# A change to a kernel

A Trainium2 kernel in raw Bass. Each change is traced through the code before it is run; then its result is given, and at the end why.

## The kernel

This version passes the check below. Parts that the changes do not touch are left out, as marked.

~~~python
from collections import namedtuple
from contextlib import ExitStack
import numpy as np
import concourse.bass as bass
from concourse import mybir
F32 = mybir.dt.float32
F32R = mybir.dt.float32r
BF16 = mybir.dt.bfloat16
I32 = mybir.dt.int32
I16 = mybir.dt.int16
U16 = mybir.dt.uint16
ALU = mybir.AluOpType
# ... lines 13 to 15 left out
P = 128
# ... lines 17 to 19 left out
def wait(eng, sem, value):
    if not isinstance(value, int) or value > 0:
        eng.wait_ge(sem, value)
# ... lines 23 to 95 left out
    def sb(self, name, shape, dt):
        return self.stack.enter_context(self.nc.sbuf_tensor(name, shape, dt))
# ... lines 98 to 109 left out
def prepare_weights(nc, T, bank, raw, loaded, count):
    with ExitStack() as stack:
        core = Core(nc, stack)
# ... lines 113 to 119 left out
        def _(act):
            act.wait_ge(loaded, 16 * count)
            nc.scalar.copy(T["gate_up"][0][:, :, :, :], raw["gu"][:, :, :, :]).then_inc(gu_hi, 1)
            nc.scalar.copy(T["wv"][0][:, :], raw["wv"][:, :]).then_inc(wv_hi, 1)
            for k in range(2):
                act.wait_ge(qk_turned, k + 1)
                nc.scalar.copy(T["wk"][0][:, 4 * k:4 * k + 4, :], bank[k][:, :].rearrange("p (j c) -> p j c", j=4)).then_inc(wk_hi, 1)
# ... lines 127 to 156 left out
        core = Core(nc, stack)
# ... lines 158 to 203 left out
        core = Core(nc, stack)
# ... lines 205 to 253 left out
def attention0(nc, dram, T, bank, later, loaded):
    NB = T["batches"]
    S = 77
    W = 4 * S
    ROWS = 103
    CHUNKS = (0, ROWS, W - ROWS)
    PIECES = []
    for c, first in enumerate(CHUNKS):
        for i in range(4):
            lo, hi = max(S * i, first + (c == 2)), min(S * i + S, first + ROWS)
# ... lines 264 to 267 left out
    with ExitStack() as stack:
        core = Core(nc, stack, clear=True)
# ... lines 270 to 281 left out
        flat = core.sb("a0_ctx_by_row", [ROWS, 4, 3 * D], F32)
        v = core.sb("a0_v_by_row", [ROWS, 4, 3, 4, 32], F32)
        own = core.sb("a0_own_head", [ROWS, 3, 1, 4], F32)
        owns = core.sb("a0_own_heads", [ROWS, 3, 4, 4], F32)
# ... lines 286 to 289 left out
        turnedP = core.sb("a0_turned_probs", [ROWS, 2, 4, 3 * P], F32)
# ... lines 291 to 301 left out
        turned = core.sem("a0_turned")
# ... lines 303 to 315 left out
        kept = core.sem("a0_turned_probs_kept")
        av_done = core.sem("a0_av_done")
# ... lines 318 to 325 left out
        def _(sp):
# ... lines 327 to 329 left out
            def load(b, k, first):
                if not first:
                    wait(sp, v_ready, b - 3)
                    wait(sp, ctx_stat_done, b - 3)
                    wait(sp, turned, b - 3)
# ... lines 335 to 363 left out
        def _(pool):
# ... lines 365 to 378 left out
            def values(t, k):
                pool.wait_ge(flat_in[k], 24 * (t - k) + 96)
                wait(pool, av_done, t - 3)
                nc.gpsimd.tensor_tensor(v[:, k, :, :, :].rearrange("s c g (i d) -> s (c g i) d", i=4),
                                        flat[:, k, :].rearrange("s (n d) -> s n d", d=8),
                                        owns[:, :, :, :].rearrange("s c g i -> s (c g i)").unsqueeze(2).to_broadcast([ROWS, 48, 8]), ALU.mult).then_inc(v_ready, 1)
# ... lines 385 to 388 left out
            def step(batch, k):
                n, t = batch(0), batch(1)
# ... lines 391 to 395 left out
                if t is not None:
                    values(t, (k + 1) % 4)
            by_head(0, 0)
            pool.wait_ge(owns_ready, 1)
            values(0, 0)
            pipelined_by_four(pool, NB, 3, step)
        @block.vector
        def _(dve):
# ... lines 404 to 411 left out
            def low_keys(t):
                dve.wait_ge(k_hi_ready, t + 1)
                dve.wait_ge(q_hi_ready, t + 1)
                wait(dve, kb_ready, 2 * t)
                nc.vector.tensor_tensor(k_lo[:, :], TURN[:, P:P + S], k_hi[:, :].bitcast(F32), ALU.subtract).then_inc(k_lo_ready, 1)
            def low_queries(t, p):
                dve.wait_ge(q_hi_ready, t + 1)
                wait(dve, masked, 4 * (t - 1))
                nc.vector.tensor_tensor(q_lo[:, p, :], TURN[:, 0:P], q_hi[:, p, :].bitcast(F32), ALU.subtract).then_inc(q_lo_ready, 1)
# ... lines 421 to 424 left out
            def invert(n, half, p):
                h = slice(8 * half, 8 * half + 8)
                dve.wait_ge(exp_done, 4 * n + 2 * half + 2)
                nc.vector.tensor_reduce(den[:, h], probs[:, p, h, :], AX.X, ALU.add).then_inc(den_done, 1)
                dve.wait_ge(den_done, 2 * n + half + 1)
                nc.vector.reciprocal(rden[:, h], den[:, h]).then_inc(rden_done, 1)
# ... lines 431 to 433 left out
            def statistics(b):
                dve.wait_ge(x_ready, b + 1)
                nc.vector.bn_stats(T["x_stats"][:, b, :], T["x"][:, b, :])
            def step(batch, k):
                done, n, t = batch(-3), batch(0), batch(1)
# ... lines 439 to 446 left out
                if t is not None:
                    low_keys(t)
                    low_queries(t, (k + 1) % 2)
                if done is not None:
                    statistics(done)
                if t is not None:
                    ctx_statistics(t, (k + 1) % 4)
                if n is not None:
                    invert(n, 0, k % 2)
                    if k == 3 and t is not None:
                        mask_rows(batch.group + 1)
                    invert(n, 1, k % 2)
            nc.vector.scalar_tensor_tensor(offset[:, :, :], T["mean"][:, :, :], -1.0, T["rstd"][:, :, :], ALU.mult, ALU.mult).then_inc(offset_ready, 1)
            mask_rows(0)
            low_keys(0)
            low_queries(0, 0)
            ctx_statistics(0, 0)
            for c, i, lo, hi, _ in PIECES:
                nc.vector.tensor_reduce(own[:, c, :, i:i + 1], T["ident"][0:ROWS, lo:hi].unsqueeze(1), AX.X, ALU.add).then_inc(own_ready, 1)
            dve.wait_ge(own_ready, len(PIECES))
            nc.vector.tensor_copy(owns[:, :, :, :], own[:, :, :, :].to_broadcast([ROWS, 3, 4, 4])).then_inc(owns_ready, 1)
            pipelined_by_four(dve, NB, 3, step)
        @block.scalar
        def _(act):
            nc.scalar.preload_act_table(ACT.Exp)
            act.wait_ge(zeroed, 4)
            def high_rows(t, p):
                act.wait_ge(turned, t + 1)
                wait(act, kb_ready, 2 * t)
                nc.scalar.copy(k_hi[:, :], TURN[:, P:P + S]).then_inc(k_hi_ready, 1)
                wait(act, masked, 4 * (t - 1))
                nc.scalar.copy(q_hi[:, p, :], TURN[:, 0:P]).then_inc(q_hi_ready, 1)
            def normal_rows(t):
                wait(act, turned, t)
                nc.scalar.activation(xn[:, :], T["x"][:, t, :], ACT.Identity, bias=offset[:, t, :], scale=T["rstd"][:, t, :]).then_inc(xn_ready, 1)
# ... lines 482 to 486 left out
            def keep_probs(m, g, p):
                act.wait_ge(probs_turned, 4 * m + g + 1)
                wait(act, av_done, m - 1)
                nc.scalar.copy(turnedP[:, p, g, :], PT[g % 2][0:ROWS, 0:3 * P]).then_inc(kept, 1)
            def keep_outputs(m):
                act.wait_ge(av_done, m + 1)
                wait(act, y_done, m)
                nc.scalar.copy(oT[:, :], AV[:, 0:128]).then_inc(oT_ready, 1)
            def step(batch, k):
                late, last, n, t, ahead = batch(-2), batch(-1), batch(0), batch(1), batch(2)
# ... lines 497 to 504 left out
                if ahead is not None:
                    normal_rows(ahead)
# ... lines 507 to 509 left out
                if late is not None:
                    keep_outputs(late)
            act.wait_ge(offset_ready, 1)
            normal_rows(0)
            high_rows(0, 0)
            normal_rows(1)
            pipelined_by_four(act, NB, 3, step)
        @block.tensor
        def _(pe):
            pe.wait_ge(zeroed, 4)
            def turn_rows(t, k):
                pe.wait_ge(xn_ready, t + 1)
                pe.wait_ge(ctx_in[k], 4 * (t - k) + 16)
                wait(pe, q_lo_ready, t)
                wait(pe, k_lo_ready, t)
                pe.transpose(TURN[:, 0:P], xn[:, :], T["ident"][:, :])
                pe.transpose(TURN[:, P:P + S], ctx[:, k, :], T["ident"][0:S, 0:S]).then_inc(turned, 1)
# ... lines 527 to 543 left out
            def turn_probs(m, g, p):
                pe.wait_ge(scaled, 2 * m + g // 2 + 1)
                wait(pe, kept, 4 * m + g - 1)
                row = probs[:, p, 4 * g:4 * g + 4, :].rearrange("p i s -> p (i s)")
                for c, first in enumerate(CHUNKS):
                    mm = pe.transpose(PT[g % 2][0:ROWS, c * P:(c + 1) * P], row[:, first:first + ROWS], T["ident"][:, :])
                mm.then_inc(probs_turned, 1)
            def weigh(m, half, k):
                if half == 0:
                    pe.wait_ge(kept, 4 * m + 4)
                    pe.wait_ge(v_ready, m + 1)
                    wait(pe, oT_ready, m)
                    wait(pe, x_ready, m)
                for c in ((0, 1), (2,))[half]:
                    for g in range(4):
                        mm = pe.matmul(AV[32 * g:32 * g + 32, 0:128], v[:, k, c, g, :],
                                       turnedP[:, k % 2, g, c * P:(c + 1) * P], start=(c == 0), stop=(c == 2))
                if half == 1:
                    mm.then_inc(av_done, 1)
# ... lines 563 to 566 left out
            def step(batch, k):
                done, late, last, n, t = batch(-3), batch(-2), batch(-1), batch(0), batch(1)
                if n is not None:
                    scores(n, k, batch.group)
# ... lines 571 to 575 left out
                if t is not None:
                    turn_rows(t, (k + 1) % 4)
# ... lines 578 to 580 left out
                if late is not None:
                    weigh(late, 0, (k + 2) % 4)
# ... lines 583 to 586 left out
                if late is not None:
                    weigh(late, 1, (k + 2) % 4)
# ... lines 589 to 592 left out
            turn_rows(0, 0)
# ... lines 594 to 685 left out
def ffn0(nc, T, bank):
    NB = T["batches"]
    NG = NB // 4
    with ExitStack() as stack:
        core = Core(nc, stack, clear=True)
# ... lines 691 to 725 left out
        def _(dve):
            dve.wait_ge(zeroed, 3)
            def add(b):
                dve.wait_ge(y_done, b + 1)
                rows = bass.ds(4 * b, 4)
                nc.vector.tensor_tensor(T["x"][:, rows, :], Y[:, :].rearrange("p (k c) -> p k c", k=4), T["x"][:, rows, :], ALU.add).then_inc(x_ready, 1)
            def statistics(b):
                dve.wait_ge(x_ready, b + 1)
                for k in range(4):
                    nc.vector.bn_stats(T["x_stats"][:, 4 * b + k, :], T["x"][:, 4 * b + k, :])
            def weigh(b, j, p):
                dve.wait_ge(hidden_done, 6 * b + j + 1)
                dve.wait_ge(spread_done, 4 * b + j - 1)
                nc.vector.tensor_tensor(hidden[:, p, j, :], SPREAD[j % 2][:, :], hidden[:, p, j, :], ALU.mult).then_inc(weighed_done, 1)
# ... lines 740 to 751 left out
            def step(late, b, n, t, p):
# ... lines 753 to 778 left out
                if b is not None:
                    hide(b, 3, p)
                    weigh(b, 2, p)
# ... lines 782 to 788 left out
                if b is not None:
                    hide(b, 4, p)
                    weigh(b, 3, p)
                if ahead:
                    choice.rank_groups(dve, base)
                if ended:
                    statistics(late - 1)
                if b is not None:
                    hide(b, 5, p)
                    weigh(b, 4, p)
                if rest:
                    choice.expert_weights(dve, at, base)
                if b is not None:
                    weigh(b, 5, p)
            pipelined_deep(dve, NG, step)
            add(NG - 1)
            statistics(NG - 1)
        @block.scalar
        def _(act):
            nc.scalar.preload_act_table(ACT.Silu)
            act.wait_ge(zeroed, 2)
            nc.scalar.copy(rows_r[0:48, :, :], T["expert_rows"][:, :, :]).then_inc(rows_ready, 1)
# ... lines 811 to 814 left out
            def step(late, b, n, t, p):
# ... lines 816 to 819 left out
                if n is not None:
                    if b is not None:
                        wait(act, up_done, 6 * b)
                    nc.scalar.copy(xT_hi[:, q, :], xT_all[:, n, :]).then_inc(hi_ready, 1)
                if b is not None:
                    activate(b, 2)
                if n is not None:
# ... lines 827 to 829 left out
                    nc.scalar.copy(combT[:, q, :], COMB[:, :]).then_inc(comb_hi_ready, 1)
# ... lines 831 to 875 left out
def score_all(nc, T, bank, xT_all, score, choice):
# ... lines 877 to 880 left out
    with ExitStack() as stack:
        core = Core(nc, stack, clear=True)
# ... lines 883 to 888 left out
        turned = core.sem("fr_turned")
# ... lines 890 to 900 left out
        def _(act):
            nc.scalar.preload_act_table(ACT.Sigmoid)
            def keep_weights(k):
                act.wait_ge(turn_done, k + 1)
                turned_weights = WEIGHTS[k][:, 0:384].rearrange("p (j c) -> p j c", j=3)
                if k == 2:
                    nc.scalar.copy(W["down"][:, :, :], turned_weights)
                    return
                nc.scalar.copy(weights[:, k, :, :], turned_weights).then_inc(weights_kept, 1)
                act.wait_ge(weights_kept, k + 1)
                nc.scalar.copy(W["gu"][0][:, k, :, :], weights[:, k, :, :]).then_inc(hi_ready, 1)
            for n in range(NG + 1):
                if n < NG:
                    act.wait_ge(turned, n + 1)
                    wait(act, logits_done, n - 1)
                    nc.scalar.copy(xT[:, n % 2, :], TURN[n % 2][:, :]).then_inc(xT_ready, 1)
                    nc.scalar.copy(xT_all[:, n, :], TURN[n % 2][:, :]).then_inc(xT_kept, 1)
# ... lines 918 to 925 left out
        def _(pe):
# ... lines 927 to 931 left out
            for n in range(NG + 1):
                if n < NG:
# ... lines 934 to 937 left out
                    mm.then_inc(turned, 1)
# ... lines 939 to 948 left out
        def _(dve):
# ... lines 950 to 971 left out
            for n in range(NG):
                wait(dve, turned, n - 1)
# ... lines 974 to 1015 left out
        step(PairedBatch(m // 4, m // 2 % 2, m % 2, n))
def pipelined_by_pairs(eng, n, behind, step):
    for m in range(4):
        step(PairedBatch(0, m // 2, m % 2, n))
    if n > 8:
        with eng.Fori(1, n // 4 - 1) as i:
            with eng.Fori(0, 2) as j:
                for k in range(2):
                    step(PairedBatch(i, j, k, None))
    for m in range(n - 4, n + behind):
        step(PairedBatch(m // 4, m // 2 % 2, m % 2, n))
def attention1(nc, dram, T, bank):
    NB = T["batches"]
    S = 77
    BLOCKS = ((0, P), (P, S))
    J = P + S
    W = J + 1
    with ExitStack() as stack:
        core = Core(nc, stack, clear=True)
        ctx = core.sb("a1_ctx", [S, 2, P], F32)
        xn = core.sb("a1_xn", [P, P], F32)
        cn = core.sb("a1_cn", [S, P], F32)
        kv = core.sb("a1_kv", [P, 2, 256], F32)
        kv_hi = core.sb("a1_kv_hi", [P, 2, 2, W], F32R)
        kv_lo = core.sb("a1_kv_lo", [P, 2, 2, W], F32R)
        q_hi = core.sb("a1_q_hi", [P, 9, 2, P], F32R)
        q_lo = core.sb("a1_q_lo", [P, 9, 2, P], F32R)
        k_hi = core.sb("a1_k_hi", [P, 9, 2, W], F32R)
        k_lo = core.sb("a1_k_lo", [P, 9, 2, W], F32R)
        v = core.sb("a1_v", [P, 2, 16, 64], F32)
        negmax = core.sb("a1_negmax", [P, 8, 2], F32)
# ... lines 1047 to 1053 stand in the diff
        cn_ready = core.sem("a1_cn_ready")
        xn_ready = core.sem("a1_xn_ready")
        turned = core.sem("a1_turned")
        kv_ready = core.sem("a1_kv_ready")
        kv_hi_ready = core.sem("a1_kv_hi_ready")
        kv_lo_ready = core.sem("a1_kv_lo_ready")
        v_done = core.sem("a1_v_done")
        v_kept = core.sem("a1_v_kept")
        q_done = core.sem("a1_q_done")
        q_hi_ready = core.sem("a1_q_hi_ready")
        q_lo_ready = core.sem("a1_q_lo_ready")
        k_done = core.sem("a1_k_done")
        k_hi_ready = core.sem("a1_k_hi_ready")
        k_lo_ready = core.sem("a1_k_lo_ready")
        scores_done = core.sem("a1_scores_done")
        max_done = core.sem("a1_max_done")
        exp_done = core.sem("a1_exp_done")
        rden_done = core.sem("a1_rden_done")
        scaled = core.sem("a1_probs_scaled")
        probs_turned = core.sem("a1_probs_turned")
        kept_by_act = core.sem("a1_turned_probs_kept_by_scalar")
        kept_by_dve = core.sem("a1_turned_probs_kept_by_vector")
        av_done = core.sem("a1_av_done")
        oT_ready = core.sem("a1_oT_ready")
        y_done = core.sem("a1_y_done")
# ... lines 1079 to 1085 stand in the diff
        FIRST_ROWS = (bank[3][:, 0:J], bank[4][:, 0:J], bank[5][:, 0:J])
        FIRST_KEYS = tuple(bank[k][:, 0:2 * W] for k in (2, 6, 7, 1, 2))
        FIRST_QUERIES = tuple(bank[k][:, 0:256] for k in (0, 3, 4, 5, 0))
        Y = NUM[:, 0:P]
        BY_ACT = (1, 3, 5, 7)
        def kept(eng, m, s):
            mine = [k for k in range(8) if (k in BY_ACT) == (s in BY_ACT)]
            wait(eng, kept_by_act if s in BY_ACT else kept_by_dve, len(mine) * m + mine.index(s) + 1)
        def unit(batch, d):
            n = batch(0)
            if n is None or (isinstance(n, int) and 4 * n + FIRST + d >= 4 * NB):
                return None
            ahead = 4 * batch.k + FIRST + d
            return 4 * n + FIRST + d, ahead % 8, batch.slot(ahead // 8 * 2 - batch.k)
        def place(c, odd):
            return 8 * odd if c == 0 else c
        def last_use(u, c):
            return u - c - 3 + c // 2 if c else u - 11
        def two(at):
            return at[:, :].rearrange("p (i j) -> p i j", i=2)
        block = stack.enter_context(nc.Block())
        @block.sync
        def _(sp):
            sp.dma_start(ctx[:, 0, :], dram["ctx"][0]).then_inc(ctx_in[0], 16)
            sp.dma_start(ctx[:, 1, :], dram["ctx"][1]).then_inc(ctx_in[1], 16)
            def park(b):
                sp.wait_ge(x_ready, b + 1)
                sp.dma_start(dram["x_parked"][b], T["x"][:, b, :]).then_inc(parked, 16)
            def load(b, k):
                sp.wait_ge(cn_ready, b - 1)
                sp.dma_start(ctx[:, k, :], dram["ctx"][b]).then_inc(ctx_in[k], 16)
            load(2, 0)
            load(3, 1)
            with sp.Fori(2, NB // 2) as pair:
                for k in range(2):
                    load(2 * pair + k, k)
                    park(2 * pair + k - 4)
            for b in range(NB - 4, NB):
                park(b)
            sp.wait_ge(parked, 16 * NB)
        @block.gpsimd
        def _(pool):
            nc.gpsimd.memset(kv[:, :, :], 0.0).then_inc(zeroed, 1)
            def scale(n, s):
                pool.wait_ge(rden_done, 8 * n + s + 1)
                nc.gpsimd.tensor_tensor(probs[:, s % 4, :, :], probs[:, s % 4, :, :],
                                        rden[:, 2 * s:2 * s + 2].unsqueeze(2).to_broadcast([P, 2, J]), ALU.mult).then_inc(scaled, 1)
            def step(batch):
                n = batch(0)
                if n is not None:
                    for s in range(8):
                        scale(n, s)
            pipelined_by_pairs(pool, NB, 1, step)
        @block.vector
        def _(dve):
            dve.wait_ge(zeroed, 1)
            def keep_max(n, d):
                dve.wait_ge(scores_done, 4 * n + d + 1)
                for e in range(2):
                    nc.vector.tensor_reduce(negmax[:, 2 * d:2 * d + 2, e], two(SCORES[d % 2][e])[:, :, 0:J],
                                            AX.X, ALU.max, negate=True).then_inc(max_done, 1)
            def invert(n, s):
                dve.wait_ge(exp_done, 8 * n + s + 1)
# ... lines 1149 to 1156 stand in the diff
                                        ALU.subtract, ALU.mult).then_inc(xn_ready, 1)
                wait(dve, ctx_in[p], t * 8 + 16 - 8 * p)
                nc.vector.tensor_scalar(cn[:, :], ctx[:, p, :], T["ctx_mean"][0:S, t, :], T["ctx_rstd"][0:S, t, :],
                                        ALU.subtract, ALU.mult).then_inc(cn_ready, 1)
            def scale_rows(t, p, source):
                dve.wait_ge(turned, t + 1)
                wait(dve, kv_hi_ready, t - 1)
                wait(dve, kv_lo_ready, t - 1)
                for k, (at, length) in enumerate(BLOCKS):
                    nc.vector.tensor_scalar(kv[:, p, at:at + length], source[:, at:at + length], T["ln_cols"][:, 2 * k:2 * k + 1],
                                            T["ln_cols"][:, 2 * k + 1:2 * k + 2], ALU.mult, ALU.add).then_inc(kv_ready, 1)
            def low_rows(t, pair, p):
                dve.wait_ge(kv_hi_ready, t + 1)
                wait(dve, v_done, 4 * (t - 3))
                nc.vector.tensor_tensor(kv_lo[:, pair, p, :], kv[:, p, 0:W], kv_hi[:, pair, p, :].bitcast(F32), ALU.subtract).then_inc(kv_lo_ready, 1)
            def low_queries(u, c, odd, source):
                at = place(c, odd)
                dve.wait_ge(q_hi_ready, u + 1)
                wait(dve, scores_done, last_use(u, c))
                nc.vector.tensor_tensor(q_lo[:, at, :, :], source.rearrange("p (b t) -> p b t", b=2),
                                        q_hi[:, at, :, :].bitcast(F32), ALU.subtract).then_inc(q_lo_ready, 1)
            def low_keys(u, c, odd, source):
                at = place(c, odd)
                dve.wait_ge(k_hi_ready, u + 1)
                wait(dve, scores_done, last_use(u, c))
                nc.vector.tensor_tensor(k_lo[:, at, :, :], source.rearrange("p (b j) -> p b j", b=2),
                                        k_hi[:, at, :, :].bitcast(F32), ALU.subtract).then_inc(k_lo_ready, 1)
            def add(b):
                dve.wait_ge(y_done, b + 1)
                nc.vector.tensor_tensor(T["x"][:, b, :], Y, T["x"][:, b, :], ALU.add).then_inc(x_ready, 1)
            def statistics(b):
                dve.wait_ge(x_ready, b + 1)
                nc.vector.bn_stats(T["x_stats"][:, b, :], T["x"][:, b, :])
                nc.vector.tensor_reduce(T["row_max"][:, b, :], T["x"][:, b, :], AX.X, ALU.max)
                nc.vector.tensor_reduce(T["row_min"][:, b, :], T["x"][:, b, :], AX.X, ALU.min)
            def step(batch):
                late, n, t = batch(-1), batch(0), batch(3)
                q = (batch.k + 3) % 2
                for d in range(4):
                    if n is not None:
                        keep_max(n, d)
                    if d == 0 and late is not None:
# ... lines 1199 to 1221 stand in the diff
            low_rows(0, 0, 0)
            scale_rows(1, 1, FIRST_ROWS[1])
            normal_rows(2, 0)
            low_rows(1, 0, 1)
            scale_rows(2, 0, FIRST_ROWS[2])
            low_rows(2, 1, 0)
            for c in range(FIRST):
                low_keys(c, c, 0, FIRST_KEYS[c])
                low_queries(c, c, 0, FIRST_QUERIES[c])
            pipelined_by_pairs(dve, NB, 1, step)
        @block.scalar
        def _(act):
            nc.scalar.preload_act_table(ACT.Exp)
            act.wait_ge(zeroed, 1)
            def exponential(n, s):
                act.wait_ge(max_done, 8 * n + 2 * (s // 2) + 2)
                wait(act, probs_turned, 8 * n + s - 3)
                for e in range(2):
                    h = 2 * s + e
                    x = nc.scalar.activation(probs[:, s % 4, e, :], two(SCORES[s // 2 % 2][e])[:, s % 2, 0:J], ACT.Exp,
                                             bias=negmax[:, s, e:e + 1], accum_out=den[:, h:h + 1])
# ... lines 1243 to 1250 stand in the diff
                    wait(act, y_done, m)
                nc.scalar.copy(oT[:, 4 * half:4 * half + 4, :], NUM[:, :].rearrange("p (k t) -> p k t", k=4)).then_inc(oT_ready, 1)
            def keep_values(n, j):
                half, k = divmod(j, 2)
                rows = BLOCKS[k][1]
                act.wait_ge(v_done, 4 * n + j + 1)
                if k == 0:
                    wait(act, av_done, 8 * n - 4 + 4 * half)
                nc.scalar.copy(v[0:rows, k, 8 * half:8 * half + 8, :],
                               VALUES[0:rows, :].rearrange("p (h d) -> p h d", h=8)).then_inc(v_kept, 1)
            def high_queries(u, c, odd, source):
                act.wait_ge(q_done, u + 1)
                wait(act, scores_done, last_use(u, c))
                nc.scalar.copy(q_hi[:, place(c, odd), :, :], source.rearrange("p (b t) -> p b t", b=2)).then_inc(q_hi_ready, 1)
            def high_keys(u, c, odd, source):
                act.wait_ge(k_done, u + 1)
                wait(act, scores_done, last_use(u, c))
                nc.scalar.copy(k_hi[:, place(c, odd), :, :], source.rearrange("p (b j) -> p b j", b=2)).then_inc(k_hi_ready, 1)
            def high_rows(t, pair, p):
                act.wait_ge(kv_ready, 2 * t + 2)
                wait(act, v_done, 4 * (t - 3))
                nc.scalar.copy(kv_hi[:, pair, p, :], kv[:, p, 0:W]).then_inc(kv_hi_ready, 1)
# ... lines 1273 to 1280 stand in the diff
                        keep_probs(late, 5 + 2 * d)
                    if d >= 2 and n is not None:
# ... lines 1283 to 1293 stand in the diff
            for t in range(3):
                high_rows(t, t // 2, t % 2)
            for c in range(FIRST):
                high_keys(c, c, 0, FIRST_KEYS[c])
                high_queries(c, c, 0, FIRST_QUERIES[c])
            pipelined_by_pairs(act, NB, 1, step)
        @block.tensor
        def _(pe):
            pe.wait_ge(zeroed, 1)
            def scores(n, batch, d):
                if batch.k == 0:
                    pe.wait_ge(q_lo_ready, 4 * n + 2 * d + 2)
                    pe.wait_ge(k_lo_ready, 4 * n + 2 * d + 2)
                wait(pe, exp_done, 8 * n + 2 * d - 2)
                for i in range(2):
                    at = place(2 * d + i, batch.slot(0))
                    for a, b in ((q_hi, k_hi), (q_hi, k_lo), (q_lo, k_hi)):
                        for e in range(2):
                            rows = slice(64 * e, 64 * e + 64)
                            mm = pe.matmul(two(SCORES[d % 2][e])[:, i, 0:W], a[rows, at, batch.k, :], b[rows, at, batch.k, :],
                                           start=(a is q_hi and b is k_hi), stop=(a is q_lo))
                mm.then_inc(scores_done, 1)
            def turn_probs(m, s):
                pe.wait_ge(scaled, 8 * m + s + 1)
                for k, (at, rows) in enumerate(BLOCKS):
                    for i in range(2):
                        mm = pe.transpose(TURNED[s % 2][0:rows, (2 * k + i) * P:(2 * k + i + 1) * P], probs[:, s % 4, i, at:at + rows], T["ident"][:, :])
                mm.then_inc(probs_turned, 1)
            def weigh(m, s):
                kept(pe, m, s)
                kept(pe, m, s + 1)
                if s == 0:
                    pe.wait_ge(v_kept, 4 * m + 2)
                    wait(pe, x_ready, m)
                if s == 4:
                    pe.wait_ge(v_kept, 4 * m + 4)
                    pe.wait_ge(oT_ready, 2 * m + 1)
                for u in (s, s + 1):
# ... lines 1332 to 1338 stand in the diff
                    kept(pe, n - 1, 6)
                else:
                    kept(pe, n, 2 * j - 2)
                half, block = divmod(j, 2)
                at, rows = BLOCKS[block]
                pair, p = batch.slot(0), batch.k
                w = slice(512 * half, 512 * half + 512)
                three_products(pe, VALUES[0:rows, :], (kv_hi[:, pair, p, at:at + rows], kv_lo[:, pair, p, at:at + rows]),
                               (T["wv"][0][:, w], T["wv"][1][:, w]), True, True).then_inc(v_done, 1)
            def queries(c, odd, to):
                three_products(pe, to, (T["wq"][0][:, c, :], T["wq"][1][:, c, :]),
                               (kv_hi[:, odd, :, 0:P], kv_lo[:, odd, :, 0:P]), True, True).then_inc(q_done, 1)
            def keys(c, odd, to):
                three_products(pe, to, (T["wk"][0][:, c, :], T["wk"][1][:, c, :]),
                               (kv_hi[:, odd, :, :], kv_lo[:, odd, :, :]), True, True).then_inc(k_done, 1)
            def turn_rows(t, to):
                pe.wait_ge(xn_ready, t + 1)
                pe.wait_ge(cn_ready, t + 1)
                pe.transpose(to[:, 0:P], xn[:, :], T["ident"][:, :])
                pe.transpose(to[:, P:J], cn[:, :], T["ident"][0:S, 0:S]).then_inc(turned, 1)
            def project(b):
                pe.wait_ge(oT_ready, 2 * b + 2)
                for k in range(8):
                    mm = pe.matmul(Y, oT[:, k, :], T["w_out1"][:, k, :], start=(k == 0), stop=(k == 7))
                mm.then_inc(y_done, 1)
# ... lines 1364 to 1380 stand in the diff
                    if n is None and d == 0:
                        pe.wait_ge(v_kept, 4 * late + 4)
                    if d == 0 and late is not None:
# ... lines 1384 to 1389 stand in the diff
                        if c == 0:
                            pe.wait_ge(kv_lo_ready, n + 4)
                        keys(c, odd, KEYS)
                        if d < 2:
                            kept(pe, n - 1, 5 + 2 * d)
                        else:
# ... lines 1396 to 1410 stand in the diff
                turn_rows(t, FIRST_ROWS[t])
            pe.wait_ge(kv_lo_ready, 2)
            pe.wait_ge(kv_ready, 6)
            for c in range(FIRST):
                if c == 4:
                    pe.wait_ge(k_lo_ready, 1)
                keys(c, 0, FIRST_KEYS[c])
                if c == 4:
                    pe.wait_ge(q_lo_ready, 1)
                queries(c, 0, FIRST_QUERIES[c])
            pe.wait_ge(k_lo_ready, FIRST)
            pe.wait_ge(q_lo_ready, FIRST)
            pipelined_by_two_pairs(pe, NB, 1, step)
def global_scale(nc, name, top, T, bank, parts):
    n = len(parts)
    with ExitStack() as stack:
        core = Core(nc, stack)
        row = core.sb(name + "_row_max", [P, n], F32)
        peak = core.sb(name + "_peak", [P, 1], F32)
        wide = core.sb(name + "_peak_wide", [P, P], F32)
        scaled = core.sb(name + "_peak_scaled", [P, n], F32)
        reduced = core.sem(name + "_reduced")
        turned = core.sem(name + "_turned")
        peak_ready = core.sem(name + "_peak_ready")
        widened = core.sem(name + "_widened")
        spread = core.sem(name + "_spread")
        scaled_ready = core.sem(name + "_scaled_ready")
        clamped = core.sem(name + "_clamped")
        inverted = core.sem(name + "_inverted")
        block = stack.enter_context(nc.Block())
        @block.vector
        def _(dve):
            for k, (maxima, _, _, _) in enumerate(parts):
                nc.vector.tensor_reduce(row[:, k:k + 1], maxima, AX.XY if len(maxima.shape) == 3 else AX.X, ALU.max).then_inc(reduced, 1)
            dve.wait_ge(turned, 1)
# ... lines 1446 to 1463 left out
        def _(pe):
            pe.wait_ge(reduced, n)
            pe.transpose(bank[0][0:n, 0:P], row[:, :], T["ident"][:, :]).then_inc(turned, 1)
            pe.wait_ge(widened, 1)
            pe.transpose(bank[1][:, 0:n], wide[0:n, :], T["ident"][0:n, 0:n]).then_inc(spread, 1)
def ffn1(nc, dram, T, bank, out):
    NB = T["batches"]
    NG = NB // 4
    with ExitStack() as kept:
        core = Core(nc, kept)
# ... lines 1474 to 1480 left out
        both = core.sb("f1_gated_and_up_step", [P, 1], F32)
# ... lines 1482 to 1484 left out
        global_scale(nc, "f1_x", kept, T, bank, [(T["row_max"][:, :, 0], *pair("x"), None)])
        quantise_x(nc, T, W, bank, codes, peaks, scales)
        global_scale(nc, "f1_gu", kept, T, bank, [(peaks[:, :, 0], *pair("gate"), None), (peaks[:, :, 1], *pair("up"), None)])
# ... lines 1488 to 1490 left out
        global_scale(nc, "f1_gd", kept, T, bank, [(peaks[:, :, :], *pair("gated"), scales["gate16"][:, :])])
# ... lines 1492 to 1496 left out
        global_scale(nc, "f1_o", kept, T, bank, [(peaks[:, :, :], *pair("o"), both[:, :])])
# ... lines 1498 to 1500 left out
        core = Core(nc, stack)
# ... lines 1502 to 1513 left out
def quantise_x(nc, T, W, bank, codes, peaks, scales):
    NG = codes.shape[1]
    with ExitStack() as stack:
        core = Core(nc, stack)
# ... lines 1518 to 1524 left out
        turned = core.sem("fq_turned")
        kept = core.sem("fq_codes_kept")
# ... lines 1527 to 1552 left out
        def _(pool):
            def step(b, n, p):
                if n is None:
                    return
                wait(pool, turned, n - 1)
                rows, wide = bass.ds(4 * n, 4), [P, 4, P]
                nc.gpsimd.tensor_tensor(xn[:, 1 - p, :, :], T["x"][:, rows, :], T["mean"][:, rows, :].to_broadcast(wide), ALU.subtract).then_inc(centred, 1)
                pool.wait_ge(centred, n + 1)
                nc.gpsimd.tensor_tensor(xn[:, 1 - p, :, :], xn[:, 1 - p, :, :], T["rstd"][:, rows, :].to_broadcast(wide), ALU.mult).then_inc(normal, 1)
            pipelined(pool, NG, step)
        @block.scalar
        def _(act):
            nc.scalar.preload_act_table(ACT.Identity)
            def keep(t, p):
                act.wait_ge(turned, t + 1)
                nc.scalar.activation(fresh[:, p, :], TURN[p][:, :], ACT.Identity, scale=inverse_x[:, :]).then_inc(kept, 1)
            def restore(t, p):
                act.wait_ge(kept, t + 1)
                wait(act, lo_ready, t - 1)
                nc.scalar.activation(xq[:, p, :], fresh[:, p, :], ACT.Identity, scale=step_x[:, :]).then_inc(xq_ready, 1)
                nc.scalar.copy(codes[:, t, :], fresh[:, p, :])
            def step(late, b, n, t, p):
                if t is not None:
                    keep(t, p)
                if n is not None:
# ... lines 1578 to 1580 left out
                    nc.scalar.copy(hi[:, 1 - p, :], xq[:, 1 - p, :]).then_inc(hi_ready, 1)
# ... lines 1582 to 1587 left out
        def _(pe):
            def turn(t, p):
                pe.wait_ge(normal, t + 1)
                wait(pe, kept, t - 1)
                for k in range(4):
                    mm = pe.transpose(TURN[p][:, k * P:(k + 1) * P], xn[:, p, k, :], T["ident"][:, :])
                mm.then_inc(turned, 1)
# ... lines 1595 to 1610 left out
def gate_and_up(nc, T, W, bank, codes, spare, peaks, scales, gated, up):
    NG = codes.shape[1]
    with ExitStack() as stack:
        core = Core(nc, stack)
# ... lines 1615 to 1664 left out
        def _(act):
            nc.scalar.preload_act_table(ACT.Sigmoid)
            def split(n, p):
                act.wait_ge(xq_ready, n + 1)
                wait(act, up_done, 3 * (n - 1))
                nc.scalar.copy(hi[:, p, :], xq[:, :]).then_inc(hi_ready, 1)
# ... lines 1671 to 1701 left out
        core = Core(nc, stack)
# ... lines 1703 to 1721 left out
def project(nc, dram, W, bank, scales, o, spare, out):
    NG = o.shape[1] // 3
    with ExitStack() as stack:
        core = Core(nc, stack)
# ... lines 1726 to 1775 left out
        def _(sp):
            rows = lambda t, g: t[bass.ds(4 * g, 4)].rearrange("b t c -> t b c")
            def load(g, p):
                sp.dma_start(x[:, p, :, :], rows(dram["x_parked"], g)).then_inc(x_in[p], 16)
            def store(g, p):
                sp.wait_ge(sum_ready, g + 1)
                sp.dma_start(rows(out, g), y[:, p, :, :]).then_inc(stored[p], 16)
# ... lines 1783 to 1796 left out
        core = Core(nc, top)
        psum = top.enter_context(nc.psum_tensor("bank", [P, 8, 512], F32))
        bank = [psum[:, k, :] for k in range(8)]
# ... lines 1800 to 1866 left out
def kernel(**inputs):
# ... lines 1868 to 1873 left out
    rows = _np.arange(128)
# ... lines 1875 to 1877 left out
    arrays = {
# ... lines 1879 to 1889 left out
        "headmask": (rows[:, None] // 8 % 4 == _np.arange(4)[None, :]).astype(_np.float32),
        "groupmask": (rows[:, None] // 32 == _np.arange(4)[None, :]).astype(_np.float32),
        "tri": _np.ascontiguousarray(_np.broadcast_to(tri, (128, 4, 4))),
        "blockstart": _np.ascontiguousarray(_np.broadcast_to(start, (128, 1024))),
        "expert_rows": _np.stack([(_np.arange(48)[:, None] % 32 == 4 * j + rows[None, :] // 32) for j in range(4)], axis=1).astype(_np.float32),
# ... lines 1895 to 1903 left out
~~~

## The check

Each version is built for the chip and then run in the instruction-level simulator with its race detector on. The run must end, and the outputs must be finite and agree with the reference within bounds. A version can fail by a data race, a semaphore race, a deadlock, NaN or inf, wrong values, a read of memory that it has not written, or a refusal by the build. The simulator fills memory that was never written with NaN and refuses most reads of bytes that still belong to an earlier tile. The race detector takes semaphore waits and drains, with what follows from them, as order. Queue order serves between TensorE's matmuls and transposes, except in the row-tile case below; on another engine it does not order a compute instruction's write after an earlier compute instruction's read, whatever the distance. It also counts as data races, when nothing orders them, two engines on one PSUM bank and 32-partition quadrant, reads included; two matmuls from different row tiles of one tiling mode into one bank and quadrant; and two Pool instructions in which different Q7 cores both read or both write the same 16 partitions, the cores being counted from each operand's start partition. A wait on an engine's compute instruction covers its earlier compute instructions. Most reads of SBUF or PSUM bytes last written under another tensor's name are refused, padding included.

## Change 1, to the kernel above

~~~diff
--- before.py
+++ after.py
@@ -1047,7 +1047,7 @@
         den = core.sb("a1_den", [P, 16], F32)
         rden = core.sb("a1_rden", [P, 16], F32)
         probs = core.sb("a1_probs", [P, 4, 2, J], F32)
-        turnedP = core.sb("a1_turned_probs", [P, 4, 2, 2, P], F32)
+        turnedP = core.sb("a1_turned_probs", [P, 8, 2, 2, P], F32)
         oT = core.sb("a1_oT", [P, 8, P], F32)
         ctx_in = [core.sem(f"a1_ctx_in{k}") for k in range(2)]
         zeroed = core.sem("a1_zeroed")
@@ -1079,7 +1079,7 @@
         x_ready = core.sem("a1_x_ready")
         parked = core.sem("a1_parked")
         NUM, SCORES = bank[3], (bank[4:6], bank[6:8])
-        QUERIES, ROWS = bank[0][:, 0:256], bank[0][:, 256:256 + J]
+        QUERIES, ROWS = bank[0][:, 0:256], bank[1][:, 0:J]
         KEYS, VALUES = bank[2][:, 0:2 * W], bank[1]
         TURNED = (bank[1], bank[0])
         FIRST = 5
@@ -1149,8 +1149,8 @@
                 nc.vector.reciprocal(rden[:, 2 * s:2 * s + 2], den[:, 2 * s:2 * s + 2]).then_inc(rden_done, 1)
             def keep_probs(m, s):
                 dve.wait_ge(probs_turned, 8 * m + s + 1)
-                wait(dve, av_done, 8 * m + s - 3)
-                nc.vector.tensor_copy(turnedP[:, s % 4, :, :, :], TURNED[s % 2][:, :].rearrange("p (k h t) -> p k h t", k=2, h=2)).then_inc(kept_by_dve, 1)
+                wait(dve, av_done, 8 * m + s - 7)
+                nc.vector.tensor_copy(turnedP[:, s, :, :, :], TURNED[s % 2][:, :].rearrange("p (k h t) -> p k h t", k=2, h=2)).then_inc(kept_by_dve, 1)
             def normal_rows(t, p):
                 wait(dve, turned, t)
                 nc.vector.tensor_scalar(xn[:, :], T["x"][:, t, :], T["mean"][:, t, :], T["rstd"][:, t, :],
@@ -1199,23 +1199,23 @@
                         keep_probs(late, 6)
                     if d and n is not None:
                         keep_probs(n, 2 * d - 2)
+                    if d == 1 and t is not None:
+                        scale_rows(t, q, ROWS)
                     if d == 2 and t is not None:
                         low_rows(t, batch.slot(3), q)
                     if n is not None:
                         invert(n, 2 * d)
-                        if unit(batch, d):
-                            low_keys(*unit(batch, d), KEYS)
-                            low_queries(*unit(batch, d), QUERIES)
-                    if d == 1 and t is not None:
-                        scale_rows(t, q, ROWS)
+                    if d == 0 and t is not None:
+                        normal_rows(t, q)
+                    if d == 3 and late is not None:
+                        statistics(late)
+                    if unit(batch, d):
+                        low_keys(*unit(batch, d), KEYS)
+                        low_queries(*unit(batch, d), QUERIES)
+                    if n is not None:
+                        invert(n, 2 * d + 1)
                     if d == 2 and late is not None:
                         add(late)
-                    if n is not None:
-                        invert(n, 2 * d + 1)
-                    if d == 0 and t is not None:
-                        normal_rows(t, q)
-                    if d == 2 and late is not None:
-                        statistics(late)
             normal_rows(0, 0)
             scale_rows(0, 0, FIRST_ROWS[0])
             normal_rows(1, 1)
@@ -1243,8 +1243,8 @@
                 x.then_inc(exp_done, 1)
             def keep_probs(m, s):
                 act.wait_ge(probs_turned, 8 * m + s + 1)
-                wait(act, av_done, 8 * m + s - 3)
-                nc.scalar.copy(turnedP[:, s % 4, :, :, :], TURNED[s % 2][:, :].rearrange("p (k h t) -> p k h t", k=2, h=2)).then_inc(kept_by_act, 1)
+                wait(act, av_done, 8 * m + s - 7)
+                nc.scalar.copy(turnedP[:, s, :, :, :], TURNED[s % 2][:, :].rearrange("p (k h t) -> p k h t", k=2, h=2)).then_inc(kept_by_act, 1)
             def keep_outputs(m, half):
                 act.wait_ge(av_done, 8 * m + 4 * half + 4)
                 if half == 0:
@@ -1273,8 +1273,6 @@
             def step(batch):
                 late, n, t = batch(-1), batch(0), batch(3)
                 for d in range(4):
-                    if d in (0, 2) and late is not None:
-                        keep_outputs(late, d // 2)
                     if d == 2 and t is not None:
                         high_rows(t, batch.slot(3), (batch.k + 3) % 2)
                     if d < 2 and late is not None:
@@ -1283,11 +1281,11 @@
                         keep_probs(n, 2 * d - 3)
                     if n is not None:
                         exponential(n, 2 * d)
-                        if unit(batch, d):
-                            high_keys(*unit(batch, d), KEYS)
-                            if d == 1 and t is not None:
-                                act.wait_ge(turned, t + 1)
-                            high_queries(*unit(batch, d), QUERIES)
+                    if d in (0, 2) and late is not None:
+                        keep_outputs(late, d // 2)
+                    if unit(batch, d):
+                        high_keys(*unit(batch, d), KEYS)
+                        high_queries(*unit(batch, d), QUERIES)
                     if n is not None:
                         exponential(n, 2 * d + 1)
                         keep_values(n, d)
@@ -1332,7 +1330,7 @@
                     for k, (_, rows) in enumerate(BLOCKS):
                         for e in range(2):
                             mm = pe.matmul(NUM[64 * e:64 * e + 64, (u % 4) * P:(u % 4 + 1) * P], v[0:rows, k, 2 * u + e, :],
-                                           turnedP[0:rows, u % 4, k, e, :], start=(k == 0), stop=(k == 1))
+                                           turnedP[0:rows, u, k, e, :], start=(k == 0), stop=(k == 1))
                 mm.then_inc(av_done, 2)
             def values(n, batch, j):
                 if j == 0:
@@ -1364,17 +1362,18 @@
             def step(batch):
                 late, n, t = batch(-1), batch(0), batch(3)
                 for d in range(4):
-                    following = None
+                    following = unit(batch, d)
                     if n is not None:
-                        following = unit(batch, d)
                         scores(n, batch, d)
                         before = 4 * n + FIRST + d
                         pe.wait_ge(q_lo_ready, min(before, 4 * NB) if isinstance(n, int) else before)
-                    if d == 2 and t is not None:
-                        pe.wait_ge(kv_ready, 2 * t + 2)
                     if d < 2 and late is not None:
+                        if batch.n is not None:
+                            kept(pe, late, 3 + 2 * d)
                         turn_probs(late, 5 + 2 * d)
                     if d >= 2 and n is not None:
+                        if batch.n is not None:
+                            kept(pe, n - (d == 2), 7 if d == 2 else 1)
                         turn_probs(n, 2 * d - 3)
                     if n is not None:
                         wait(pe, v_kept, 4 * n + d)
@@ -1384,6 +1383,13 @@
                         turn_probs(late, 6)
                     if d and n is not None:
                         turn_probs(n, 2 * d - 2)
+                    if d < 3 and late is not None:
+                        weigh(late, 2 + 2 * d)
+                    if d == 3 and n is not None:
+                        weigh(n, 0)
+                    if d == 1 and t is not None:
+                        kept(pe, n, 0)
+                        turn_rows(t, ROWS)
                     if following:
                         u, c, odd = following
                         pe.wait_ge(k_lo_ready, u)
@@ -1396,15 +1402,11 @@
                             kept(pe, n, 2 * d - 3)
                         queries(c, odd, QUERIES)
                     if d == 1 and t is not None:
-                        turn_rows(t, ROWS)
+                        pe.wait_ge(kv_ready, 2 * t + 2)
+                    if n is not None:
+                        values(n, batch, d)
                     if d == 2 and late is not None:
                         project(late)
-                    if n is not None:
-                        values(n, batch, d)
-                    if d < 2 and late is not None:
-                        weigh(late, 4 + 2 * d)
-                    if d >= 2 and n is not None:
-                        weigh(n, 2 * d - 4)
             for k in range(2):
                 pe.matmul(SCORES[1][k][:, :], kv[:, 0, 0:P], kv[:, :, :], start=True, stop=True)
             for t in range(3):
~~~

### Trace

1. Hunks in order.
- `turnedP` grows from 4 to 8 slots, 8192 to 16384 bytes per partition.
- `ROWS` moves from bank 0, columns 256:461, to bank 1, columns 0:205.
- The DVE and ACT `keep_probs` use slot `s` and wait `av_done` at `8m+s-7`.
- The DVE step moves `scale_rows` before the inverts, `normal_rows` before `low_keys`, `add` to the end of d=2, and `statistics` to d=3.
- The ACT step moves `keep_outputs` after the first `exponential`, and drops the `turned` wait before `high_queries`.
- `weigh` reads `turnedP[0:rows, u, ...]`.
- The PE step adds `kept` waits for peeled batches, moves `weigh` earlier, moves `turn_rows` before `keys`, moves the `kv_ready` wait to d=1, and puts `project` after `values`.

2. Space: the 8 KiB growth is not small, but the sizes of `T` (x over all batches, weights) are left out, so no total can be formed. The printed `a1_` tensors come to roughly 100 KiB of about 208 KiB usable. That leaves an unresolved but modest risk.

3. `turnedP` slots. Can slot `s` of batch m be overwritten before `weigh(m-1, ...)` has read it? Each `weigh` ends with `mm.then_inc(av_done, 2)`, so the pair holding s in m-1 completes at 8(m-1)+s+1 for odd s, and at s+2 for even s. For s=7 the wait is 8m, which is all of m-1. For s=0 it is 8m-7, and steps of two make that 8m-6, which is pair 0. For m=0 the value is at most 0 and `wait` skips it. This closes.

4. PE order for batch n, late=n-1:
- d=0: scores 0, turn(late,5), turn(late,6), weigh(late,2), keys, queries, values 0.
- d=1: scores 1, turn(late,7), turn(n,0), weigh(late,4), turn_rows, keys, queries, `kv_ready`, values 1.
- d=2: scores 2, turn(n,1), turn(n,2), weigh(late,6), keys, queries, values 2, project.
- d=3: scores 3, turn(n,3), turn(n,4), weigh(n,0), keys, queries, values 3.

5. Bank 1 (even turns, VALUES, now ROWS). Does `turn_rows` overwrite something still being read?
- `turn_probs(n,0)` follows `wait(pe, v_kept, 4 * n + d)` with d=1, so ACT has left values 0.
- `kept(pe, n, 0)` then waits for DVE's copy of turn 0, and only then are the rows written.
- `pe.wait_ge(kv_ready, 2 * t + 2)` holds values 1 until both `scale_rows` reads are over.
- At d=2, turn 2 waits v_kept 4n+2, and values 2 waits `kept(pe, n, 2 * j - 2)`, which is kept(n,2).
- In the last batches t is None, and the previous row reads were already waited for.

Bank 1 is ordered throughout, and ACT and DVE never read it together.

6. Bank 0 (odd turns, QUERIES). ACT's removed `act.wait_ge(turned, t + 1)` kept it off bank 0 while PE wrote rows there. With rows in bank 1, only PE, the query readers and ACT's copies of the odd turns remain. `high_queries` waits q_done, `low_queries` waits q_hi_ready, and PE waits q_lo_ready 4n+5+d before the next odd turn. Queries at d=0,1 wait kept(n-1,5 or 7), and at d=2,3 kept(n,1 or 3), so the odd turn was copied out.

7. What if no unit follows? Then those waits vanish. For n=NB-2, `4*n+FIRST+d` reaches 4NB at d=3; for n=NB-1 no unit exists. The added waits supply kept(late,3), kept(late,5), kept(n-1,7) and kept(n,1) before turns 5, 7, 1 and 3. At n=0, d=2, kept(-1,7) is 4·(-1)+3+1=0 and is skipped. They apply only where `batch.n is not None`; the printed sibling pipelines pass None in their loops, where units always follow. PE's own driver is left out.

8. Bank 3 (NUM, Y).
- weigh(late,2) brings av_done to 8late+4; `keep_outputs(late,0)` copies the whole bank.
- weigh(late,4) waits `oT_ready` 2late+1.
- weigh(late,6) gives 8late+8; keep_outputs(late,1) copies, and project waits oT_ready 2late+2.
- `add(late)` reads Y and raises x_ready to n; weigh(n,0) at d=3 waits `x_ready, m` with m=n.

No write meets a read. `oT` half 0 of the next batch waits y_done.

9. `v`. keep_values(n,0) waits av_done 8n-4, meaning late's pairs 0 and 2. That is weigh(late,2), issued before values(n,0). keep_values(n,2) waits 8n, meaning weigh(late,6), issued before values(n,2). weigh(n,0) waits v_kept 4n+2 and weigh(late,4) waits v_kept 4late+4. This closes.

10. Cycle at d=0? PE turn 6 needs invert(late,6), run at DVE's previous d=3. weigh(late,2) needs kept 2 and 3, from previous d=2 and d=3. ACT runs keep 5, exp 0, then keep_outputs(late,0), which needs weigh(late,2), before high_keys. PE weighs before keys, and queries needs only kept 5. No cycle.

11. Cycle at d=1? DVE blocks in `scale_rows` until turn_rows(t). That needs normal_rows(t) at DVE d=0, turn(n,0) with scale 0 from invert(n,0) at d=0, keep(n,0), which precedes scale_rows, and weigh(late,4) with oT_ready from ACT d=0. Nothing behind scale_rows is needed. values 1 then waits kv_ready, which DVE reaches before any inverse of d=1. No cycle.

12. Cycle at d=2? ACT: high_rows (kv_ready from d=1, v_done 4n), keep(n,1), exp 4 (turn 0), keep_outputs(late,1) (weigh 6), then high_keys. PE's weigh 6 needs kept 6 (DVE d=0) and kept 7 (ACT d=1). Turn 2 needs invert(n,2) of d=1. DVE's invert 4 needs exp 4, which precedes keep_outputs. exp 5 needs turn 1, already issued. `add(late)` follows invert 5 and waits project, which follows values 2. PE needs x_ready only at d=3. No cycle.

13. d=3 and tail. exp 7 needs turn 3, whose scale comes from invert(n,3) of DVE d=1. `statistics` waits `x_ready, b + 1`, met by add at d=2. With n None, `unit` returns None at its first test; weigh 2, 4, 6 and project still run, and turn 6 has v_kept 4late+4.

14. Other reuse. `kv[:, p]` keeps its waits at t-1 for kv_hi and kv_lo. `xn` and `cn` are rewritten after `turned` t. kv_hi and kv_lo are rewritten after v_done 4(t-3). keys for c=0 at d=3 wait kv_lo_ready n+4, and low_rows(n+3) runs at d=2. Exponential probs slots still wait probs_turned 8n+s-3.

15. Unwritten bytes? ACT copies all 128 partitions of bank 0 though block 1 fills 77 rows. Rows formerly covered columns 256:461 there; now earlier phases must have written them. Columns 461:512 already depended on those phases in the passing version, and `weigh` reads only `0:rows`, so stale finite data is harmless. The earlier writers are mostly left out: a small residual.

16. Weighing up: the riskiest new access is `turn_rows` into bank 1, closed before by `kept(pe, n, 0)` and after by the kv_ready wait. No printed line yields a race or a cycle. Residual doubts are SBUF space and earlier contents of bank 0. The forecast is a pass.

Verdict before the run: it passes the check (chance of passing: 86 in 100).

### Result

The version passed the check. It also gave the right result on a Trainium2 chip.

## Why change 1 passed

A near version failed with a data race:

~~~text
PsumBankConflict: PSUM bank conflict (core 0): PE WRITE(bank) and the earlier Activation READ(bank) both use PSUM bank 0, partitions 0-31, and nothing orders them: the earlier instruction is Activation instruction #3171 and engine PE is only synchronized with Activation instructions through #3170.
Prior Instruction I-7366 : ACT TensorCopy wait:S[a1_av_done]>=492 out=[dt.float32@a1_turned_probs_set+1536:[[4096, 128], [1, 512]]] in=[dt.float32@bank_set:[[4096, 128], [1, 512]]]  update:S[a1_turned_probs_kept_by_scalar]++1
[cut]
~~~

From that version to this one:

~~~diff
--- before.py
+++ after.py
@@ -1369,6 +1369,10 @@
                         pe.wait_ge(q_lo_ready, min(before, 4 * NB) if isinstance(n, int) else before)
                     if d < 2 and late is not None:
+                        if batch.n is not None:
+                            kept(pe, late, 3 + 2 * d)
                         turn_probs(late, 5 + 2 * d)
                     if d >= 2 and n is not None:
+                        if batch.n is not None:
+                            kept(pe, n - (d == 2), 7 if d == 2 else 1)
                         turn_probs(n, 2 * d - 3)
                     if n is not None:
~~~

The weakest place is bank 0 in the last batches. The rule, from the check and the message, is that PE may not write a bank and quadrant while ACT's read is unordered.

In the passing kernel `weigh(n, 2 * d - 4)` at d=3 was pair 2. Its `kept(pe, m, s + 1)` waited for copy 3 before turn 5 of the same batch, which PE issues in the next batch's step. Now pair 2 is `weigh(late, 2 + 2 * d)`, after turn 5. Normally `kept(pe, n, 2 * d - 3)` before `queries` replaces that wait, but it needs a following unit. For n=NB-2 at d=3, 4n+5+3 equals 4NB, so there is none.

`kept(pe, late, 3 + 2 * d)` before `turn_probs(late, 5 + 2 * d)` closes the gap. The near version lacks it. Its ACT instruction waits 492 = 8·62+3-7 and writes element offset 1536 = 3·512, so it is copy 3 of batch 62. The PE write is likely turn 5 of that batch.

At d=3 PE waits `v_kept` 4·62+3, reaching the ACT copy of values 2, which is likely #3170. The copy #3171 follows it directly. Batch 62 as NB-2 is likely; NB is not printed.

The trace in hindsight. The forecast was right, and step 7 decided it by finding the vanished waits and the `kept` lines that replace them. It did not say that the moved `weigh` had held that order before.

Step 1's "moves `weigh` earlier" is false across quarters. Pair 0 goes from the end of d=2 to d=3, pair 2 from d=3 to the next batch's d=0, pair 4 from d=0 to d=1, and pair 6 from d=1 to d=2, so each pair runs later.

Step 2's "roughly 100 KiB" is 94,208 bytes, or 92 KiB.

Steps 2, 7 and 15 rested on left-out lines: the sizes of `T`, PE's driver and the earlier writers. The pass settles those doubts for this version. The near version was not run on a chip as far as shown.

To carry over. When a pipelined PE block that also waits for PSUM copies is moved past a write to that bank, check the peeled last batches, where a replacement wait under `if following:` no longer runs.
